# A change to a kernel

A Trainium2 kernel in raw Bass. Each change is traced through the code before it is run; then its result is given, and at the end why.

## The inputs

The reference program's inputs, by name, type and shape:

~~~text
x: float32 [8, 128, 256]
fside_S2_0: float32 [128]
ctx_2048: float32 [8, 128, 256]
L0_attn_W_q: float32 [256, 256]
L0_attn_W_kv: float32 [256, 256]
L0_attn_W_o: float32 [256, 256]
L0_xattn_k: float32 [16, 256]
L0_ffn_W1: float32 [8, 256, 512]
L0_ffn_b1: float32 [8, 512]
L0_ffn_W2: float32 [8, 512, 512]
L0_ffn_b2: float32 [8, 512]
L0_ffn_W3: float32 [8, 512, 256]
L0_ffn_b3: float32 [8, 256]
L0_ffn_Wg: float32 [256, 8]
L0_ffn_bg: float32 [8]
L1_attn_Wqa: float32 [256, 192]
L1_attn_Wqb: float32 [192, 2048]
L1_attn_Wkva: float32 [256, 128]
L1_attn_Wkvb: float32 [64, 3072]
L1_attn_Wo: float32 [2048, 256]
L1_xattn_wq: float32 [256, 256]
L1_xattn_bq: float32 [256]
L1_xattn_wkv: float32 [512, 256]
L1_xattn_bkv: float32 [512]
L1_xattn_wp: float32 [256, 256]
L1_xattn_bp: float32 [256]
L1_ffn_w_gate: float32 [1024, 256]
L1_ffn_w_up: float32 [1024, 256]
L1_ffn_w_down: float32 [256, 1024]
~~~

## The kernel

This version passes the check below. Parts that the changes do not touch are left out, as marked.

~~~python
from contextlib import ExitStack
import numpy as np
import concourse.bass as bass
from concourse import mybir
P = 128
NT = 8
D = 256
DC = D // P
NE = 8
FH = 512
FC = FH // P
CH = 8
# ... lines 13 to 63 left out
    parts["before"] = np.tile(np.tril(np.ones((NE, NE))).reshape(1, -1), (P, 1))
# ... lines 65 to 71 left out
def decoder_kernel(nc, a, out):
    with ExitStack() as ctx:
        named = {}
        def sem(name):
            if name not in named:
                named[name] = ctx.enter_context(nc.semaphore(name))
            return named[name]
        def sb(name, shape, dt=F32, scope=ctx):
            return scope.enter_context(nc.sbuf_tensor(name, shape, dt))
        bank = [ctx.enter_context(nc.psum_tensor(f"bank{k}", [P, 512], F32)) for k in range(8)]
        ncol = max(hi for _, hi in CONST_AT.values())
# ... lines 83 to 107 left out
        identb = sb("identb", [P, P], BF16)
# ... lines 109 to 297 left out
        def _(sp):
# ... lines 299 to 389 left out
        def _(pool):
# ... lines 391 to 418 left out
            for h in range(HG):
                if h >= 2:
                    pool.wait_ge(sem("conv_psum"), 2 * (h - 1))
                for c in range(DC):
                    g = slice(CH * h, CH * h + CH)
                    nc.gpsimd.tensor_tensor(
                        kvp[:, h % 2, c, :].rearrange("p (b i j) -> p b i j", b=NT, i=CH),
                        xnT[:, c, :, g].unsqueeze(3).to_broadcast([P, NT, CH, CH]),
                        cxT[:, c, :, g].unsqueeze(2).to_broadcast([P, NT, CH, CH]),
# ... lines 428 to 440 left out
            def rope_q(i, u, g):
                v = qs[:, u, 4 * g:4 * g + 4, 64:128]
                pairs = v.rearrange("p h (f two) -> p h f two", two=2)
                cosb = cst["cos"].unsqueeze(1).to_broadcast([P, 4, 64])
                sinb = cst["sin"].rearrange("p (f two) -> p f two", two=2).unsqueeze(1).to_broadcast([P, 4, 32, 2])
# ... lines 446 to 452 left out
            def divide(i, j):
                u, hs = j // 4, slice(4 * (j % 4), 4 * (j % 4) + 4)
                pool.wait_ge(sem("r4_ready"), i * 8 + (j + 1))
                nc.gpsimd.tensor_tensor(sm[:, u, hs, :], sm[:, u, hs, :],
                                        rinv[:, u, hs].unsqueeze(2).to_broadcast([P, 4, P]), ALU.mult).then_inc(sem("p4_ready"), 1)
# ... lines 458 to 474 left out
            nc.gpsimd.tensor_tensor(x[:], x[:], bp5[:].unsqueeze(1).to_broadcast([P, NT, D]), ALU.add).then_inc(sem("prep5_pool"), 1)
# ... lines 476 to 480 left out
        def _(act):
# ... lines 482 to 522 left out
            nc.scalar.copy(identb[:], cst["ident"]).then_inc(sem("prep1_ready"), 1)
# ... lines 524 to 730 left out
                act.wait_ge(sem("w6T_psum"), k + 1)
                b16 = bank[2 + k][:].bitcast(BF16)
                dst = fguT[:, k % 2, k // 2, :] if k < 4 else fdT[:, 4 * (k - 4):4 * (k - 4) + 4, :].rearrange("p c n -> p (c n)")
                nc.scalar.copy(dst, b16).then_inc(sem("w6T_ready"), 1)
# ... lines 735 to 737 left out
            act.wait_ge(sem("xn_scaled"), 1)
            for t in range(SCALED_BY_VECTOR, NT):
                nc.scalar.activation(xn[:, t, :], xn[:, t, :], ACT.Copy, bias=ROUND, scale=xsc[:, 2, t:t + 1]).then_inc(sem("xn_scaled"), 1)
# ... lines 741 to 764 left out
        def _(dve):
# ... lines 766 to 785 left out
            def normalise(s, n, lo, hi):
# ... lines 787 to 794 left out
                for t in range(lo, hi):
                    nc.vector.tensor_scalar(xn[:, t, :], x[:, t, :], mv[:, t, 0:1], rs[:, t, 1:2], ALU.subtract, ALU.mult).then_inc(sem("xn_ready"), 1)
# ... lines 797 to 811 left out
            def unit_coefficients(t):
                dve.wait_ge(sem("qk_ready"), t + 1)
                for w in range(2):
                    v = qk[:, t, D * w:D * w + D].rearrange("p (a h k) -> p a h k", a=2, k=8)
                    r = rn[:, 1, 32 * t + 16 * w:32 * t + 16 * w + 16].unsqueeze(1).unsqueeze(3).to_broadcast([P, 2, 16, 8])
# ... lines 817 to 842 left out
            for k in range(4):
                two = slice(2 * k, 2 * k + 2)
                dve.wait_ge(sem("xn_ready"), NT + 2 * k + 2)
# ... lines 846 to 854 left out
            for h in range(HG):
                g = slice(CH * h, CH * h + CH)
                for lc in range(DC):
# ... lines 858 to 861 left out
                    nc.vector.tensor_tensor(yx[:, lc, :].rearrange("p (b j i) -> p b j i", b=NT, j=CH),
                                            bank[b][:].rearrange("p (b i j) -> p b j i", b=NT, i=CH),
                                            cxT[:, lc, :, g].unsqueeze(2).to_broadcast([P, NT, CH, CH]),
# ... lines 865 to 880 left out
            bg8 = bg[:].unsqueeze(1).to_broadcast([P, NT, NE])
            then(nc.vector.tensor_tensor(lg[:], bank[7][:, 0:64].rearrange("p (t e) -> p t e", e=NE), bg8, ALU.add))
            then(nc.vector.tensor_reduce(gm[:], lg[:], AX.X, ALU.max))
            nc.vector.tensor_tensor(lg[:], lg[:], gm[:].unsqueeze(2).to_broadcast([P, NT, NE]), ALU.subtract).then_inc(sem("route_ready"), 1)
# ... lines 885 to 887 left out
            then(nc.vector.tensor_tensor(gw[:], gw[:], gs[:, 1, :].unsqueeze(2).to_broadcast([P, NT, NE]), ALU.mult))
# ... lines 889 to 896 left out
            iota = cst["iota"][:, 0:NE].unsqueeze(1).to_broadcast([P, NT, NE])
            burst(nc.vector.tensor_tensor(pick[:, r], iota, topf[:, :, r:r + 1].to_broadcast([P, NT, NE]), ALU.is_equal) for r in range(2))
            nc.vector.tensor_tensor(sel[:], pick[:, 0], pick[:, 1], ALU.add).then_inc(sem("route_ready"), 1)
            burst(nc.vector.tensor_tensor(pickw[:, r], pick[:, r], top[:, :, r:r + 1].to_broadcast([P, NT, NE]), ALU.mult) for r in range(2))
# ... lines 901 to 904 left out
            count = bank[4][:, 64:128].rearrange("p (t e) -> p t e", e=NE)
            then(nc.vector.tensor_copy(pre[:, 1, :], count[:, 0, :]))
            for t in range(1, NT):
                then(nc.vector.tensor_tensor(pre[:, t + 1, :], pre[:, t, :], count[:, t, :], ALU.add))
# ... lines 909 to 911 left out
            then(nc.vector.tensor_tensor(tri[:], cst["before"].rearrange("p (e f) -> p e f", e=NE), tl[:, 0, :].unsqueeze(1).to_broadcast([P, NE, NE]), ALU.mult))
# ... lines 913 to 916 left out
            then(nc.vector.tensor_tensor(sel[:], sel[:], tl[:, 2, :].unsqueeze(1).to_broadcast([P, NT, NE]), ALU.add))
# ... lines 918 to 920 left out
            then(nc.vector.tensor_tensor(eidg[:], cst["iota"].unsqueeze(2).to_broadcast([P, 16, NE - 1]),
                                         tl[:, 1, 0:NE - 1].unsqueeze(1).to_broadcast([P, 16, NE - 1]), ALU.is_ge))
# ... lines 923 to 973 left out
            nc.vector.tensor_tensor(bkm[:], bk5[:].unsqueeze(2).to_broadcast([P, DC, 2]), cst["parity"].unsqueeze(1).to_broadcast([P, DC, 2]), ALU.mult).then_inc(sem("bkm_ready"), 1)
            for k in range(4):
                dve.wait_ge(sem("prep5_psum"), k + 1)
                nc.vector.tensor_tensor(vpad[:, 2 * k:2 * k + 2, :, 0:16], bank[VALUE_BANKS[k]][:].rearrange("p (t h d) -> p t h d", t=2, d=16),
                                        bv5[:].rearrange("p (h d) -> p h d", d=16).unsqueeze(1).to_broadcast([P, 2, H4, 16]), ALU.add).then_inc(sem("v5_ready"), 1)
# ... lines 979 to 992 left out
            def project_head(p):
                dve.wait_ge(sem("o_psum"), p + 1)
                heads = bank[1][:].rearrange("p (h d) -> p h d", h=H4)
                then(nc.vector.reciprocal(i5[:, p % 2, :].unsqueeze(2), heads[:, :, 16:17]))
                nc.vector.tensor_tensor(o5[:, p % 2, :].rearrange("p (h d) -> p h d", h=H4), heads[:, :, 0:16],
                                        i5[:, p % 2, :].unsqueeze(2).to_broadcast([P, H4, 16]), ALU.mult).then_inc(sem("o5_read"), 1)
# ... lines 999 to 1045 left out
            causal = cst["causal"].unsqueeze(1).to_broadcast([P, 4, P])
# ... lines 1047 to 1082 left out
            def quantise_x(s, low):
                dve.wait_ge(sem("xn_ready"), NT * s)
                then(nc.vector.tensor_reduce(xsc[:, 0, :], xn[:], AX.X, ALU.max, apply_absolute_value=True))
                scales(xsc[:, 1, :], xsc[:, 2, :], xsc[:, 0, :], s == 5)
                dve.sem_inc(sem("xn_scaled" if s == 6 else "scale5_ready"), 1)
                burst(nc.vector.tensor_scalar(xn[:, t, :], xn[:, t, :], xsc[:, 2, t:t + 1], ROUND, ALU.mult, ALU.add)
                      for t in range(SCALED_BY_VECTOR if s == 6 else NT))
                if s == 6:
                    dve.wait_ge(sem("xn_scaled"), 1 + NT - SCALED_BY_VECTOR)
# ... lines 1092 to 1112 left out
                dve.wait_ge(sem("out5_psum"), p + 1)
                if p >= 2:
                    dve.wait_ge(sem("x5_added"), p - 1)
                nc.vector.scalar_tensor_tensor(ot[:, p % 2, :], bank[3][:, 0:D], osc[:, p, 1:2], ewb[:], ALU.mult, ALU.mult).then_inc(sem("ot_ready"), 1)
            def ternary(w):
                dve.wait_ge(sem("w6_rounded"), w + 1)
                then(nc.vector.tensor_scalar(fi[:, w, :], fw[:, w, :], -ROUND, 1.0, ALU.add, ALU.min))
                nc.vector.tensor_scalar(fi[:, w, :], fi[:, w, :], -1.0, None, ALU.max).then_inc(sem("w6_ternary"), 1)
            dve.wait_ge(sem("prep5_pool"), 1)
            dve.wait_ge(sem("prep5_act"), 10)
            for p in range(NT + 2):
                if p < NT:
                    most(p)
                if p >= 2:
                    add_output5(p - 2)
                if 1 <= p <= NT:
                    project_head(p - 1)
                    project_rest(p - 1)
                if p == 2:
                    dve.wait_ge(sem("w6_psum"), 1)
                    then(nc.vector.tensor_scalar(fws[:, 2, :], bank[2][:, 0:3], 1.0 / (1024 * D), EPS, ALU.mult, ALU.add))
                    nc.vector.reciprocal(fws[:, 3, :], fws[:, 2, :]).then_inc(sem("w6_scale"), 1)
                if 4 <= p < 7:
                    ternary(p - 4)
            for t in range(NT - 2):
                stats(6, t)
            layernorm(6)
            quantise_x(6, -128.0)
            burst(nc.vector.tensor_scalar(fsg[:, :, w], xsc[:, 1, :], fws[:, 2, w:w + 1], None, ALU.mult) for w in range(2))
            xiT_copy(6)
            dve.sem_inc(sem("x6_added"), 2)
            def scales6(i, u):
                nc.vector.tensor_copy(fsn[:, u, :], fsg[:, bass.ds(i * 2 + u, 1), :].rearrange("p t w -> p (t w)")).then_inc(sem("fsn_ready"), 1)
            def gated(i, u):
                def step(n, ins):
                    ins.then_inc(sem("f_step"), 1)
                    dve.wait_ge(sem("f_step"), i * 10 + (5 * u + n))
                dve.wait_ge(sem("fsn_ready"), i * 2 + (u + 1))
                dve.wait_ge(sem("gu_psum"), i * 4 + (2 * u + 2))
                for k in range(2):
                    dve.wait_ge(sem("silu_ready"), i * 4 + (2 * u + k + 1))
                    ins = nc.vector.scalar_tensor_tensor(fh[:, u, 512 * k:512 * k + 512], bank[4 + k][:], fsn[:, u, 1:2], fg[:, u, 512 * k:512 * k + 512],
                                                         ALU.mult, ALU.mult)
                    step(k + 1, ins)
                step(3, nc.vector.tensor_reduce(fsd[:, u, 0:1], fh[:, u, :], AX.X, ALU.max, apply_absolute_value=True))
                step(4, nc.vector.tensor_scalar(fsd[:, u, 1:2], fsd[:, u, 0:1], 1.0 / 127.0, EPS, ALU.mult, ALU.add))
                nc.vector.reciprocal(fsd[:, u, 2:3], fsd[:, u, 1:2]).then_inc(sem("f_step"), 1)
            def quantised(i, u):
                dve.wait_ge(sem("fq_ready"), i * 2 + (u + 1))
                nc.vector.tensor_scalar(fsd[:, u, 3:4], fsd[:, u, 1:2], fws[:, 2, 2:3], None, ALU.mult).then_inc(sem("fq_step"), 1)
                nc.vector.tensor_scalar(fq[:, u, :], fq[:, u, :], -ROUND, 127.0, ALU.add, ALU.min).then_inc(sem("fq_step"), 1)
                dve.wait_ge(sem("fq_step"), i * 4 + (2 * u + 2))
                nc.vector.tensor_scalar(fhi[:, u, :], fq[:, u, :], -128.0, None, ALU.max).then_inc(sem("fhi_ready"), 1)
            def add_down(i, u):
                dve.wait_ge(sem("down_psum"), i * 2 + (u + 1))
                xt = x[:, bass.ds(i * 2 + u, 1), :].rearrange("p t d -> p (t d)")
                nc.vector.scalar_tensor_tensor(xt, bank[7][:, 0:D], fsd[:, u, 3:4], xt, ALU.mult, ALU.add).then_inc(sem("x6_added"), 1)
            last = NT // 2 - 1
            scales6(0, 0)
            scales6(0, 1)
            gated(0, 0)
            scales6(1, 0)
            gated(0, 1)
            quantised(0, 0)
            with dve.Fori(0, last - 1) as i:
                for u in range(2):
                    scales6(i + 1 + u, 1 - u)
                    gated(i + 1, u)
                    add_down(i, u)
                    quantised(i + u, 1 - u)
            scales6(last, 1)
            gated(last, 0)
            add_down(last - 1, 0)
            quantised(last - 1, 1)
            gated(last, 1)
            add_down(last - 1, 1)
            quantised(last, 0)
            quantised(last, 1)
            add_down(last, 0)
            add_down(last, 1)
# ... lines 1193 to 1198 stand in the diff
                        pe.wait_ge(sem("xn_ready"), NT * (s - 1) + 4 * half + 4)
                        for k in range(4):
                            last = nc.tensor.transpose(bank[2 * half + c][:, P * k:P * k + P], xn[:, 4 * half + k, P * c:P * c + P], ident)
                        last.then_inc(sem("xnT_psum"), 1)
            def all_xnT(s):
                pe.wait_ge(sem("xnT_act"), 2 * s)
                pe.wait_ge(sem("xnT_dve"), 2 * s)
            pe.wait_ge(sem("const_loaded"), 32)
            pe.wait_ge(sem("w1_loaded"), 48)
            for oc in range(DC):
                for dc in range(DC):
                    last = nc.tensor.transpose(bank[4][:, D * oc + P * dc:D * oc + P * dc + P], wo[:, dc, P * oc:P * oc + P], ident)
            last.then_inc(sem("prep1_psum"), 1)
            for ic in range(DC):
                for w, src in enumerate((wq, wkv)):
                    for oc in range(DC):
                        last = nc.tensor.matmul(bank[5 + ic][:, D * w:D * w + D], src[:, oc, P * ic:P * ic + P],
                                                cst["fourier"][:, D * oc:D * oc + D], start=(oc == 0), stop=(oc == DC - 1))
                last.then_inc(sem("prep1_psum"), 1)
            transposes(1)
            all_xnT(1)
            pe.wait_ge(sem("prep1_ready"), 3)
            for t in range(NT):
                if t >= 4:
                    pe.wait_ge(sem("qk_ready"), t - 3)
                for c in range(DC):
                    last = nc.tensor.matmul(bank[t % 4][:], xnT[:, c, t, :], toF[:, c, :], start=(c == 0), stop=(c == DC - 1))
                last.then_inc(sem("qk_psum"), 1)
            pe.wait_ge(sem("prep1_ready"), 1)
            for part in range(3):
                dst = (bank[7][:, 0:D], bank[7][:, D:2 * D], bank[4][:, 0:D])[part]
                for oc in range(DC):
                    last = nc.tensor.matmul(dst, cst["inverse"][:, 384 * oc + P * part:384 * oc + P * part + P], woT[:, oc, :],
                                            start=(oc == 0), stop=(oc == DC - 1))
                if part:
                    last.then_inc(sem("prep1_psum"), 1)
            pe.wait_ge(sem("prep1_ready"), 5)
            def attention_out(t):
                pe.wait_ge(sem("products_ready"), t + 1)
                if t >= 4:
                    pe.wait_ge(sem("x1_added"), t - 3)
                for j in range(4):
                    last = nc.tensor.matmul(bank[t % 4][:, 0:D], pr[:, t % 2, j, :], toO[:, min(j, 2), :], start=(j == 0), stop=(j == 3))
                last.then_inc(sem("attn_psum"), 1)
            for t in range(NT):
                b = bank[4 + t % 4]
                pe.wait_ge(sem("qkn_ready"), 2 * t + 2)
                if t >= 4:
                    pe.wait_ge(sem("kqT_ready"), t - 3)
                for part in range(2):
                    nc.tensor.matmul(b[:, P * part:P * part + P], qk[:, t, D + P * part:D + P * part + P], cst["upper"], start=True, stop=True)
                for part in range(2):
                    last = nc.tensor.transpose(b[:, D + P * part:D + P * part + P], qk[:, t, P * part:P * part + P], ident)
                last.then_inc(sem("kq_psum"), 1)
                if t >= 1:
                    attention_out(t - 1)
            attention_out(NT - 1)
            pe.wait_ge(sem("kqT_ready"), NT)
            pe.wait_ge(sem("s2_loaded"), 48)
            transposes(2)
            for k in range(4):
                pe.wait_ge(sem("wsk_ready"), k + 1)
                nc.tensor.matmul(bank[4 + k][:], cst["group8"], wsk[:, 2 * k:2 * k + 2, :].rearrange("p t d -> p (t d)"),
                                 start=True, stop=True).then_inc(sem("skip_psum"), 1)
            all_xnT(2)
            for h in range(HG):
                pe.wait_ge(sem("kvp_ready"), 2 * h + 2)
                if h >= 2:
                    pe.wait_ge(sem("yx_ready"), 2 * (h - 1))
                nc.tensor.matmul(bank[2 * (h % 2)][:], tap[:, h, 0:P], kvp[:, h % 2, 0, :], start=True, stop=True).then_inc(sem("conv_psum"), 1)
                nc.tensor.matmul(bank[2 * (h % 2) + 1][:], tap[:, h, P:2 * P], kvp[:, h % 2, 0, :], start=True, stop=False)
                nc.tensor.matmul(bank[2 * (h % 2) + 1][:], tap[:, h, 0:P], kvp[:, h % 2, 1, :], start=False, stop=True).then_inc(sem("conv_psum"), 1)
            pe.wait_ge(sem("yT_ready"), 2 * HG)
            pe.wait_ge(sem("skip_added"), 4)
            for k in range(4):
                for tt in range(2):
                    for c in range(DC):
                        last = nc.tensor.transpose(bank[4 + k][:, D * tt + P * c:D * tt + P * c + P], yT[:, c, 2 * k + tt, :], ident)
                last.then_inc(sem("conv_out_psum"), 1)
            pe.wait_ge(sem("gate_loaded"), 80)
# ... lines 1279 to 1406 left out
            def turn_pair(i):
                pe.wait_ge(sem("xn_ready"), 3 * NT + 2 * i + 2)
# ... lines 1409 to 1451 left out
                    pe.wait_ge(sem("qT_ready"), i * 8 + (j - 1))
                else:
                    pe.wait_ge(sem("pT_ready"), i * 8 + (j - 3))
                for k in range(4):
                    last = nc.tensor.transpose(bank[3 + g % 2][:, P * k:P * k + P], qs[:, u, 4 * g + k, :], ident)
                last.then_inc(sem("t4_psum"), 1)
            def scores(i, u, g):
                pe.wait_ge(sem("qT_ready"), i * 8 + (4 * u + g + 1))
                pe.wait_ge(sem("kT_ready"), i + 1)
                pe.wait_ge(sem("s4_masked"), i * 8 + (4 * u + g + 1))
                for k in range(4):
                    last = nc.tensor.matmul(bank[5 + g % 2][:, P * k:P * k + P], qT[:, u, 4 * g + k, :], kT[:, u, :], start=True, stop=True)
                last.then_inc(sem("s4_psum"), 1)
            def turn_p(i, u, g):
                pe.wait_ge(sem("p4_ready"), i * 8 + (4 * u + g + 1))
                if u == 0:
                    pe.wait_ge(sem("qT_ready"), i * 8 + (g + 5))
                else:
                    pe.wait_ge(sem("pT_ready"), i * 8 + (4 * u + g + 1))
                for k in range(4):
                    last = nc.tensor.transpose(bank[3 + g % 2][:, P * k:P * k + P], sm[:, u, 4 * g + k, :], ident)
                last.then_inc(sem("pt4_psum"), 1)
            def values(i, u, after):
                pe.wait_ge(sem("x4_added"), i * 2 + (u + 1))
                if after is None:
                    pe.wait_ge(sem("oT_ready" if u else "kT_ready"), i * 4 + 2 if u else i + 1)
                elif u == 0:
                    pe.wait_ge(sem("lat_copied"), after + 1)
                else:
                    pe.wait_ge(sem("kvr_ready"), after * 2 + 1)
                pe.wait_ge(sem("pT_ready"), i * 8 + (4 * u + 6))
                pairs = pT[:, u].rearrange("p (j odd) s -> p odd j s", odd=2)
                for k in range(2):
                    for odd in range(2):
                        last = nc.tensor.matmul(bank[7 if k == 0 else 0][64 * odd:64 * odd + 64, :], kvr[:, u, 0:64], pairs[:, odd, 4 * k:4 * k + 4, :], start=True, stop=True)
                    last.then_inc(sem("pv_psum"), 1)
            def output(i, u, lo, hi):
                pe.wait_ge(sem("oT_ready"), i * 4 + (2 * u + 1 + (lo >= 4)))
                for j in range(lo, hi):
                    last = nc.tensor.matmul(bank[7][:, 0:D], oT[:, u, j, :], wvo[:, j, :], start=(j == 0), stop=(j == H4 // 2 - 1))
                if hi == H4 // 2:
                    last.then_inc(sem("out4_psum"), 1)
            def pair4(i, after):
                turn_q(i, 0, 0)
                turn_keys(i)
                turn_q(i, 0, 1)
                if after is not None:
                    pe.wait_ge(sem("kT_ready"), i + 1)
                    latents(after)
                for j in range(1, 8):
                    if j >= 2:
                        turn_q(i, j // 4, j % 4)
                    scores(i, (j - 1) // 4, (j - 1) % 4)
                    if after is not None:
                        if j % 2:
                            queries_low(after, j - 1)
                        queries_high(after, j - 1)
                    if j >= 4:
                        turn_p(i, 0, j - 4)
                scores(i, 1, 3)
                if after is not None:
                    queries_high(after, 7)
                turn_p(i, 1, 0)
                values(i, 0, after)
                turn_p(i, 1, 1)
                turn_p(i, 1, 2)
                if after is not None:
                    pe.wait_ge(sem("oT_ready"), i * 4 + 2)
                    key_latents(after, 0)
                turn_p(i, 1, 3)
                if after is not None:
                    turn_kv(after, 0)
                output(i, 0, 0, 4)
                output(i, 0, 4, 8)
                values(i, 1, after)
                output(i, 1, 0, 4)
                if after is not None:
                    pe.wait_ge(sem("oT_ready"), i * 4 + 4)
                    key_latents(after, 1)
                output(i, 1, 4, 6)
# ... lines 1532 to 1538 stand in the diff
            pe.wait_ge(sem("prep5_act"), 8)
            queries_low(0, 0)
            queries_high(0, 0)
            key_latents(0, 0)
            queries_high(0, 1)
            turn_kv(0, 0)
            queries_low(0, 2)
            queries_high(0, 2)
            turn_pair(2)
            queries_high(0, 3)
            queries_low(0, 4)
            queries_high(0, 4)
            pe.wait_ge(sem("kvr_ready"), 1)
            key_latents(0, 1)
            queries_high(0, 5)
            turn_pair(3)
            turn_kv(0, 1)
            queries_low(0, 6)
            queries_high(0, 6)
            queries_high(0, 7)
            pe.wait_ge(sem("xnT_act"), 10)
            for i in range(NT // 2):
                pair4(i, i + 1 if i + 1 < NT // 2 else None)
            x_done(pe, 4, NT - 1)
            pe.wait_ge(sem("w5_loaded"), 64)
            pe.wait_ge(sem("prep1_ready"), 6)
            def turn_x(s):
                pe.wait_ge(sem("xi_ready"), s - 4)
                for c in range(DC):
                    b16 = bank[c + (4 if s == 5 else 0)][:].bitcast(BF16)
                    for t in range(NT):
                        last = nc.tensor.transpose(b16[:, P * t:P * t + P], xi[:, t, P * c:P * c + P], identb[:])
                    last.then_inc(sem("xiT_psum"), 1)
            pe.wait_ge(sem("eqi_ready"), 1)
            b16 = bank[6][:].bitcast(BF16)
            for w in range(2):
                for ic in range(DC):
                    for oc in range(DC):
                        at = 512 * w + D * ic + P * oc
# ... lines 1578 to 1583 stand in the diff
                                 start=True, stop=True).then_inc(sem("prep5_psum"), 1)
            turn_x(5)
            pe.wait_ge(sem("xiT_ready"), 2)
            pe.wait_ge(sem("prep5_act"), 10)
            for k in range(4):
                half, c = k // 2, k % 2
                for ic in range(DC):
                    last = nc.tensor.matmul(bank[QUERY_BANKS[k]][:], ewT[:, 0, ic, P * c:P * c + P],
                                            xiT[:, ic, 4 * half:4 * half + 4, :].rearrange("p t s -> p (t s)"), start=(ic == 0), stop=(ic == DC - 1))
                last.then_inc(sem("prep5_psum"), 1)
            def queries_keys(p):
                pe.wait_ge(sem("prep5_act"), 14 if p < 4 else 16)
                if p == 0:
                    pe.wait_ge(sem("prep5_act"), 12)
                    pe.wait_ge(sem("v5_ready"), 4)
                if p >= 1:
                    pe.wait_ge(sem("n5_ready"), 4 * p)
                    pe.wait_ge(sem("nT_ready"), p)
                if p >= 2:
                    pe.wait_ge(sem("o5_read"), p - 1)
                if p >= 3:
                    pe.wait_ge(sem("ot_ready"), p - 2)
                for c in range(DC):
                    for r in range(4):
                        rows = slice(32 * r, 32 * r + 32)
                        last = nc.tensor.matmul(bank[r][:, D * c:D * c + D], q5T[rows, c, p, :], kx2[rows, c, p].rearrange("p a s -> p (a s)"), start=True, stop=True)
                        if c == DC - 1:
                            last.then_inc(sem("s5_psum"), 1)
            def turn_most(p):
                pe.wait_ge(sem("n5_ready"), 4 * p + 4)
                nc.tensor.transpose(bank[0][:, 0:P], n4[:, p % 2, :], ident).then_inc(sem("nT_psum"), 1)
            def keys_queries(p):
                pe.wait_ge(sem("nT_ready"), p + 1)
                if p == 0:
                    pe.wait_ge(sem("q5r_ready"), 4)
                if p >= 1:
                    pe.wait_ge(sem("oTs_ready"), p)
                if p >= 2:
                    pe.wait_ge(sem("oiT_ready"), p - 1)
                for j in range(4):
                    c, par = j // 2, j % 2
                    for r in range(4):
                        rows = slice(32 * r, 32 * r + 32)
                        nc.tensor.matmul(bank[4 + r][:, P * j:P * j + P], kx2[rows, c, p, par, :], q5T[rows, c, p, :], start=True, stop=False)
                    for r in range(4):
                        rows = slice(32 * r, 32 * r + 32)
                        last = nc.tensor.matmul(bank[4 + r][:, P * j:P * j + P], cst["spot"][rows, P * j:P * j + P], n4s[rows, p % 2, :], start=False, stop=True)
                        if j == 3:
                            last.then_inc(sem("sT5_psum"), 1)
            def values5(p):
                for rr in range(2):
                    pe.wait_ge(sem("exp5_ready"), 4 * p + 2 * rr + 2)
                    for c in range(DC):
                        for r in range(2 * rr, 2 * rr + 2):
                            for par in range(2):
                                h, group, slot = 8 * c + 2 * r + par, 2 * (r % 2) + par, 2 * c + rr
                                last = nc.tensor.matmul(bank[4][32 * group:32 * group + 32, P * slot:P * slot + P], vpad[:, p, h, :],
                                                        pT5[:, p % 2, r, 2 * c + par, :], start=True, stop=True)
                last.then_inc(sem("pv5_psum"), 1)
            def turn_heads(p):
                pe.wait_ge(sem("oTs_ready"), p + 1)
                for slot in range(4):
                    last = nc.tensor.transpose(bank[1][:, P * slot:P * slot + P], oTs[:, p % 2, P * slot:P * slot + P], ident)
                last.then_inc(sem("o_psum"), 1)
            def turn_o5(p):
                pe.wait_ge(sem("oi_ready"), p + 1)
                b16 = bank[5][:, 0:P].bitcast(BF16)
                for c in range(DC):
                    last = nc.tensor.transpose(b16[:, P * c:P * c + P], oi[:, p % 2, P * c:P * c + P], identb[:])
                last.then_inc(sem("oiT_psum"), 1)
            def output5(p):
                pe.wait_ge(sem("oiT_ready"), p + 1)
                for c in range(DC):
                    last = nc.tensor.matmul(bank[3][:, 0:D], oiT[:, p % 2, c, :], ewT[:, 1, c, :], start=(c == 0), stop=(c == DC - 1))
                last.then_inc(sem("out5_psum"), 1)
            queries_keys(0)
            for p in range(NT + 2):
                if p < NT:
                    turn_most(p)
                if p >= 2:
                    output5(p - 2)
                if 1 <= p <= NT:
                    turn_heads(p - 1)
                if p == 2:
                    pe.wait_ge(sem("w6_magnitudes"), 3)
                    nc.tensor.matmul(bank[2][:, 0:3], cst["ones"], fws[:, 0, :], start=True, stop=True).then_inc(sem("w6_psum"), 1)
                if p < NT:
                    keys_queries(p)
                if p == 2:
                    pe.wait_ge(sem("w6_scale"), 1)
                if p + 1 < NT:
                    queries_keys(p + 1)
                if p < NT:
                    values5(p)
                if 1 <= p <= NT:
                    turn_o5(p - 1)
            def turn_ternary(w):
                for ic in range(DC):
                    b16 = bank[2 + 2 * w + ic][:].bitcast(BF16)
                    for oc in range(8):
                        last = nc.tensor.transpose(b16[:, P * oc:P * oc + P], fi[:, w, D * oc + P * ic:D * oc + P * ic + P], identb[:])
                    last.then_inc(sem("w6T_psum"), 1)
            x_done(pe, 5, NT - 1)
            pe.wait_ge(sem("w6_ternary"), 3)
            turn_ternary(0)
            turn_ternary(1)
            for q in range(2):
                b16 = bank[6 + q][:].bitcast(BF16)
                for k in range(4):
# ... lines 1693 to 1698 stand in the diff
            def gate_up(i, u, before):
                for k in range(4):
                    if k == 2 and before is not None:
                        pe.wait_ge(sem("f_step"), before[0] * 10 + (5 * before[1] + 2))
                    for ic in range(DC):
                        last = nc.tensor.matmul(bank[2 * u + k if k < 2 else 2 + k][:], xiT[:, ic, bass.ds(i * 2 + u, 1), :].rearrange("p t s -> p (t s)"),
                                                fguT[:, ic, k // 2, 512 * (k % 2):512 * (k % 2) + 512], start=(ic == 0), stop=(ic == DC - 1))
                    if k % 2:
                        last.then_inc(sem("gu_psum"), 1)
            def down(i, u):
                pe.wait_ge(sem("fhi_ready"), i * 2 + (u + 1))
                b16 = bank[6][:].bitcast(BF16)
                for c in range(8):
                    last = nc.tensor.transpose(b16[:, P * c:P * c + P], fhi[:, u, P * c:P * c + P], identb[:])
                last.then_inc(sem("fhT_psum"), 1)
                pe.wait_ge(sem("fhT_ready"), i * 2 + (u + 1))
                pe.wait_ge(sem("x6_added"), i * 2 + (u + 2))
                for c in range(8):
                    last = nc.tensor.matmul(bank[7][:, 0:D], fhT[:, u, c, :], fdT[:, c, :], start=(c == 0), stop=(c == 7))
                last.then_inc(sem("down_psum"), 1)
            gate_up(0, 0, None)
            gate_up(0, 1, (0, 0))
            with pe.Fori(0, NT // 2 - 1) as i:
                for u in range(2):
                    gate_up(i + 1, u, (i + u, 1 - u))
                    down(i, u)
            for u in range(2):
                down(NT // 2 - 1, u)
    return nc
_INS = ['x', 'fside_S2_0', 'ctx_2048', 'L0_attn_W_q', 'L0_attn_W_kv', 'L0_attn_W_o', 'L0_ffn_W1', 'L0_ffn_b1',
        'L0_ffn_W2', 'L0_ffn_b2', 'L0_ffn_W3', 'L0_ffn_b3', 'L0_ffn_Wg', 'L0_ffn_bg',
        'L1_attn_Wqa', 'L1_attn_Wkva', 'L1_attn_Wo', 'L1_xattn_wq', 'L1_xattn_bq',
        'L1_xattn_bkv', 'L1_xattn_wp', 'L1_xattn_bp', 'L1_ffn_w_gate', 'L1_ffn_w_up', 'L1_ffn_w_down']
def kernel(**inputs):
    import concourse.bacc as _bacc
    from concourse import mybir as _mybir
    from concourse.bass_utils import run_bass_kernel_spmd as _run
    nc = _bacc.Bacc("TRN2", target_bir_lowering=False, num_devices=1)
    host = {name: np.ascontiguousarray(inputs[name]) for name in _INS}
    taps = inputs["L0_xattn_k"]
    padded = np.zeros((taps.shape[0], P + D), np.float32)
    padded[:, P:] = taps
    lag = P + np.arange(D)[None, :] - np.arange(P)[:, None]
    host["taps"] = np.ascontiguousarray(padded[:, lag].transpose(1, 0, 2).reshape(P, HG * D))
    host["wkvT"] = np.ascontiguousarray(inputs["L1_xattn_wkv"].T)
    wqa = inputs["L1_attn_Wqa"]
    host["L1_attn_Wqa"] = np.ascontiguousarray(np.concatenate([wqa, wqa[:, P:]], 1))
    by_half = lambda w: w.reshape(2, 2, 4, *w.shape[1:]).transpose(1, 0, 2, *range(3, w.ndim + 2)).reshape(2, 8, *w.shape[1:])
    wqb = by_half(inputs["L1_attn_Wqb"].reshape(QL, H4, P).transpose(1, 2, 0))
    wkvb = inputs["L1_attn_Wkvb"].reshape(64, H4, 192).transpose(1, 2, 0)
    wk = by_half(wkvb[:, 0:64])
    host["wqbT"] = np.ascontiguousarray(wqb[:, :, 0:64].transpose(0, 2, 1, 3).reshape(P, 8 * QL))
    host["wkT"] = np.ascontiguousarray(wk.transpose(0, 2, 1, 3).reshape(P, 8 * 64))
    host["wvT"] = np.ascontiguousarray(wkvb[:, 64:192].transpose(1, 0, 2).reshape(P, H4 * 64))
    rope = wqb[:, :, 64:P].transpose(3, 0, 1, 2)
    low = rope[P:QL].transpose(1, 0, 2, 3).reshape(P, 1, 8, 64)
    host["wqb_rope"] = np.ascontiguousarray(np.concatenate([rope[0:P], low], 1).reshape(P, 3 * 8 * 64))
    host["ctxT"] = np.ascontiguousarray(inputs["ctx_2048"].reshape(NT, P, DC, P).transpose(3, 2, 0, 1).reshape(P, DC * NT * P))
    host["consts"] = shape_constants()[0]
    arrays, args = {}, {}
    for name, v in host.items():
        arrays[f"in_{name}"] = v
        args[name] = nc.dram_tensor(f"in_{name}", v.shape, _mybir.dt.from_np(v.dtype), kind="ExternalInput").ap()
    out = nc.dram_tensor("out_0", (NT, P, D), F32, kind="ExternalOutput").ap()
    decoder_kernel(nc, args, out)
    r = _run(nc, [arrays], core_ids=[0])
    return r.results[0]["out_0"]
~~~

## The check

Each version is built for the chip and then run in the instruction-level simulator with its race detector on. The run must end, and the outputs must be finite and agree with the reference within bounds. A version can fail by a data race, a semaphore race, a deadlock, NaN or inf, wrong values, a read of memory that it has not written, or a refusal by the build. The simulator fills memory that was never written with NaN and refuses most reads of bytes that still belong to an earlier tile.

## Change 1, to the kernel above

~~~diff
--- before.py
+++ after.py
@@ -1193,6 +1193,9 @@
         @block.tensor
         def _(pe):
             ident = cst["ident"]
+            def keep_busy(b, count):
+                for _ in range(count):
+                    nc.tensor.matmul(bank[b][:], identb[:], identb[:].unsqueeze(1).to_broadcast([P, 4, P]), start=True, stop=True)
             def transposes(s):
                 for half in range(2):
                     for c in range(DC):
@@ -1532,7 +1535,9 @@
                 if after is not None:
                     turn_kv(after, 1)
                 output(i, 1, 6, 8)
+            keep_busy(0, 10)
             turn_pair(0)
+            keep_busy(0, 4)
             pe.wait_ge(sem("xnT_act"), 7)
             latents(0)
             turn_pair(1)
@@ -1578,6 +1583,8 @@
                         last = nc.tensor.transpose(b16[:, at:at + P], eqi[:, 2 * w + oc, P * ic:P * ic + P], identb[:])
             last.then_inc(sem("prep5_psum"), 1)
             nc.tensor.matmul(bank[7][:, 0:D], cst["ones"], ediag[:].rearrange("p k n -> p (k n)"), start=True, stop=True).then_inc(sem("prep5_psum"), 1)
+            pe.wait_ge(sem("xn_ready"), 5 * NT)
+            keep_busy(3, 12)
             pe.wait_ge(sem("sdiag_ready"), NT)
             for half in range(2):
                 nc.tensor.matmul(bank[half][:], cst["ones"], sdiag[:, 4 * half:4 * half + 4, :].rearrange("p t s -> p (t s)"),
@@ -1693,6 +1700,8 @@
                     for oc in range(DC):
                         last = nc.tensor.transpose(b16[:, D * k + P * oc:D * k + P * oc + P], fi[:, 2, 1024 * oc + P * (4 * q + k):1024 * oc + P * (4 * q + k) + P], identb[:])
                 last.then_inc(sem("w6T_psum"), 1)
+            pe.wait_ge(sem("xn_scaled"), 1)
+            keep_busy(7, 10)
             turn_x(6)
             pe.wait_ge(sem("w6T_ready"), 6)
             pe.wait_ge(sem("xiT_ready"), 4)
~~~

### Trace

1. The diff, hunk by hunk.
 - Hunk 1 defines `keep_busy(b, count)`: `count` matmuls into all of `bank[b]`, `identb` as stationary and broadcast moving operand, `start=True, stop=True`, no increment.
 - Hunk 2 adds `keep_busy(0, 10)` before `turn_pair(0)` and `keep_busy(0, 4)` after it: bank 0.
 - Hunk 3 adds a wait on `xn_ready` for `5 * NT` = 40, then 12 matmuls into bank 3, before the `sdiag_ready` wait.
 - Hunk 4 adds a wait on `xn_scaled` for 1, then 10 matmuls into bank 7, before `turn_x(6)`.

2. Operands. `identb` is [128, 128] BF16. `unsqueeze(1).to_broadcast([P, 4, P])` gives 4 x 128 = 512 columns, and the output is 512 FP32 = 2048 bytes, one bank. The Trainium skill's page on PSUM allows one bank per matmul and FP32 output. Both inputs are SBUF and partitions come from dim 0. No buffer is added. Legal.

3. Is `identb` written before the first `keep_busy`? The writer is `nc.scalar.copy(identb[:], cst["ident"]).then_inc(sem("prep1_ready"), 1)`. Earlier printed waits on PE reach `prep1_ready` 5; the wait for 6 stands later, before the transposes of `eqi`. If this copy is the sixth increment, 5 does not cover it. PE has, however, passed much later ACT work, such as `xnT_act` at 4 in `all_xnT(2)`. ACT is strict FIFO, so the copy is far behind in time. Whether the ACT instructions that raise `xnT_act` come after the copy is in left-out lines. A small open risk.

4. Hunk 2, bank 0. The convolution used bank 0 in layer 2; the layer-3 lines and the bodies of `turn_pair` and `latents` are left out. `VALUE_BANKS` is also not printed, and its DVE reads come before layer 4 in DVE order. Whether bank 0 is free, and whether `turn_pair(0)` writes it, cannot be read here. Open, without a printed fault.

5. Hunk 3, bank 3. The last layer-4 writer is `turn_p(3, 1, 2)`, since `turn_p` uses `bank[3 + g % 2]`. Its reader increments `pT_ready`. `values(3, 1, None)` waits for `pT_ready` at 24 + 10 = 34. There are 32 group copies, so two earlier increments are implied; the wait of `turn_p` for `i * 8 + 5` at u=1, g=0, which frees the bank of group 2, agrees with an offset of two. All eight groups of pair 3 are therefore copied out before the final output. The printed prep between uses banks 6 and 7. Bank 3 is then free.

6. Could the new wait for 40 hang? `quantise_x(5)` waits on the same count before producing scales, and `turn_x(5)` already needs its `xi_ready`. The `sdiag` writer is left out, but nothing printed makes layer 5's normalisation wait on the `sdiag` matmuls. No cycle appears.

7. Hunk 4, the semaphore. `quantise_x(6)` does `dve.sem_inc(sem("xn_scaled"...), 1)`. ACT adds its increments only after its own `act.wait_ge(sem("xn_scaled"), 1)`. So the first count can only be DVE's. `turn_x(6)` needs the quantised data anyway, so no deadlock and no semaphore race.

8. Hunk 4, bank 7. Just before it, the loop `for q in range(2)` sets `b16 = bank[6 + q]`: q=0 fills bank 6, q=1 fills bank 7, each incrementing `w6T_psum`, the fifth and sixth counts. ACT reads with `act.wait_ge(sem("w6T_psum"), k + 1)` and `b16 = bank[2 + k]`: k=5 reads bank 7 into `fdT[:, 4:8]` and makes `w6T_ready` 6. PE's `pe.wait_ge(sem("w6T_ready"), 6)` stands after `keep_busy(7, 10)` and `turn_x(6)`. So that wait does not protect the read.

9. Does `xn_scaled` 1 imply the copy of k=5? DVE reaches it through `layernorm(6)`, the wait for `xn_ready` 48, the reduction and `scales`. None of these printed lines waits on `w6T_ready`. ACT's wait on `xn_scaled` follows its copies, but that orders ACT after DVE, not DVE after ACT. An indirect order would exist if ACT feeds `layernorm(6)` from the left-out lines 735 to 737, after the copies. That is not shown. On the printed lines, PE's write to bank 7 and ACT's read are unordered. The skill's PSUM page says such a pair on one bank and quadrant collides and corrupts the read.

10. Earlier use of bank 7, `keys_queries` in layer 5, closes: `values5(p)` waits for `exp5_ready` up to `4 * p + 4`.

11. Weighing: the strongest fault is bank 7, overwritten while ACT may still copy the sixth transposed weight block, with the protecting wait placed too late. Bank 0 and `identb` are lesser open points. If hidden ACT work orders the copies before `xn_scaled`, the version passes; otherwise the forecast is a data race in PSUM.

Verdict before the run: it fails with a data race (chance of passing: 42 in 100).

### Result

The version failed with a data race.

~~~text
PsumBankConflict: PSUM bank conflict (core 0): PE WRITE(bank7) and the earlier Activation READ(bank7) both use PSUM bank 7, partitions 0-31, and nothing orders them: the earlier instruction is Activation instruction #570 and engine PE is only synchronized with Activation instructions through #564.
Prior Instruction I-1648 : ACT TensorCopy wait:S[w6T_psum]>=6 out=[dt.bfloat16@fdT_set+1024:[[2048, 128], [1, 1024]]] in=[dt.bfloat16@bank7_set:[[1024, 128], [1, 1024]]]  update:S[w6T_ready]++1
Current Instruction I-8130 :  PE Matmult wait:S[xn_scaled]>=1 out=[dt.float32@bank7_set:[[512, 128], [1, 512]]] in=[dt.bfloat16@identb_set:[[128, 128], [0, 4], [1, 128]], dt.bfloat16@identb_set:[[128, 128], [1, 128]]] start_tensor_calc=True stop_tensor_calc=True tile_size=(128, 128) tile_position=(0, 0) 
~~~

## Trying a fix

Steps 8 and 9 found this fault. I-1648 is Activation #570, the k=5 copy from bank 7 into `fdT`; I-8130 is the first matmul of `keep_busy(7, 10)`, with PE synchronized only through #564. The wait for `w6T_ready` at 6 must precede that matmul.

~~~diff
--- before.py
+++ after.py
@@ -1701,8 +1701,8 @@
                         last = nc.tensor.transpose(b16[:, D * k + P * oc:D * k + P * oc + P], fi[:, 2, 1024 * oc + P * (4 * q + k):1024 * oc + P * (4 * q + k) + P], identb[:])
                 last.then_inc(sem("w6T_psum"), 1)
+            pe.wait_ge(sem("w6T_ready"), 6)
             pe.wait_ge(sem("xn_scaled"), 1)
             keep_busy(7, 10)
             turn_x(6)
-            pe.wait_ge(sem("w6T_ready"), 6)
             pe.wait_ge(sem("xiT_ready"), 4)
             def gate_up(i, u, before):
~~~

The sixth `w6T_ready` increment belongs to the copy k=5, so the moved wait orders the last printed read of bank 7 before the first filler matmul. The ACT copies need only `w6T_psum`, which PE has already raised to 6, so no new cycle appears. Both `turn_x(6)` and `gate_up` stay behind the wait. The remaining risk is an unseen fault on bank 0 or bank 3, but the failing run had already got as far as bank 7. Chance of passing: 93 in 100.

The patched version passed the check.

The run confirms that the moved wait cures the fault: the check passes with all four hunks of the change in place, though the patched version was not run on a chip. It gives up one overlap, since the filler matmuls in bank 7 can no longer run beside the sixth copy. In change 1 `turn_x(6)` stood in front of the wait for `w6T_ready`, so it does not stay behind that wait: the patch newly puts it there. The fillers in banks 0 and 3 are untouched. No run tested their hunks alone, so none of them is proven separately.

## Why change 1 failed

The rule is that accesses by two engines to one PSUM bank and quadrant must be ordered, as the message and the Trainium skill's page on PSUM have it. Before the change, bank 7's next writer was `down`, which follows the wait for `w6T_ready` at 6; `turn_x(6)` writes only banks 0 and 1.

A chip is exposed too: that page measures wrong reads and a hardware error when such accesses overlap, and an earlier PE write would replace data that ACT still needs. How often they overlap on a chip was not measured.

The trace in hindsight. Step 8 decided it, by the place of the wait for `w6T_ready`. Step 9 named the right pair and left one escape, hidden ACT work that feeds `layernorm(6)`; the count through which PE was synchronized closes it. The arithmetic of these steps holds: `w6T_psum` reaches 2 + 2 + 2 = 6, and k = 5 gives bank 7.

Steps 3 and 4 rested on left-out lines. The patched version keeps the `identb` reads and the bank 0 fillers, and the simulator raised no fault on them. The bank 3 fillers and the wait for 40 of steps 5 and 6 are also unchanged there.

To carry over. When filler matmuls are inserted into a PSUM bank, find that bank's last reader on another engine and check that the wait on its completion stands before the new write; a wait on a different engine's semaphore counts only if that engine was already ordered after the reader, directly or indirectly, when it signalled.
